# A change to a kernel

A Trainium2 kernel in raw Bass for eight cores. Each change is traced through the code before it is run; then its result is given, and at the end why.

## The inputs

From the reference program:

~~~python
kernel_name = 'mk_seq_postln_d1_jaxref_1024_450b25'
~~~

The reference program's inputs, by name, type and shape, before any split over the cores:

~~~text
L0_attn_input_tensor: float32 [8, 4096, 1024]
L0_attn_ln_gamma: float32 [1024]
L0_attn_ln_beta: float32 [1024]
L0_attn_W_in: float32 [1024, 4232]
L0_attn_b_in: float32 [4232]
L0_attn_A_log: float32 [8]
L0_attn_D_skip: float32 [8]
L0_attn_dt_bias: float32 [8]
L0_attn_W_out: float32 [2048, 1024]
L0_attn_b_out: float32 [1024]
L0_ffn_U1: float32 [1024, 256]
L0_ffn_V1: float32 [256, 4096]
L0_ffn_b1: float32 [4096]
L0_ffn_U2: float32 [4096, 256]
L0_ffn_V2: float32 [256, 1024]
L0_ffn_b2: float32 [1024]
~~~

## The kernel

This version passes the check below.

~~~python
import numpy as np
from contextlib import ExitStack
import concourse.bass as bass
import concourse.mybir as mybir
from concourse.bass import AP
from concourse.bass_utils import run_bass_kernel_spmd
F32 = mybir.dt.float32
I32 = mybir.dt.int32
AF = mybir.ActivationFunctionType
ALU = mybir.AluOpType
D = 1024
SEQ = 4096
HEADS = 8
T = 512
NT = SEQ // T
NC = 4
EPS = 1e-5
RING = 4
WZ, WX, WO, WU1, WVU, WV2 = 0, 8, 16, 24, 25, 33
def build_nc():
    nc = bass.Bass("TRN2", target_bir_lowering=False)
    ctx = ExitStack()
    def din(name, shape):
        return nc.dram_tensor(name, shape, F32, kind="ExternalInput")
    dx = din("x", [SEQ, D])
    dxf = din("xf", [8, 128, SEQ])
    dw = din("wst", [34, 128, 2048])
    dwbc = din("wbc", [128, 8, 128])
    dwdt = din("wdt", [128, 8, 8])
    dbz = din("bz", [128, 16])
    dbx = din("bx", [1, 2048])
    dbB = din("bB", [64, 1])
    dbC = din("bC", [64, 1])
    dbdt = din("bdt", [8, 1])
    ddtb = din("dtb", [8, 1])
    dbo = din("bo", [1, 1024])
    db1 = din("b1", [128, 32])
    db2 = din("b2", [1, 1024])
    dgam = din("gam", [128, 8])
    dbet = din("bet", [128, 8])
    dalog = din("alog", [8, 1])
    ddsk = din("dsk", [1, 8])
    dident = din("ident", [128, 128])
    dmask = din("mask", [128, 384])
    dones = din("onesc", [128, 256])
    dout = nc.dram_tensor("out", [SEQ, D], F32, kind="ExternalOutput")
    dscr = nc.dram_tensor("scr", [2, 8, T], F32, kind="Internal")
    def sb(name, *shape):
        return ctx.enter_context(nc.sbuf_tensor(name, list(shape), F32))
    uT = [sb("uT0", 128, 8, T), sb("uT1", 128, 8, T)]
    xst = [sb("xst0", 128, 1024), sb("xst1", 128, 1024)]
    r = sb("r", 128, NC, 1024)
    sz = [sb("sz0", 128, 4, T), sb("sz1", 128, 4, T)]
    xs = [sb("xs0", 128, NC, 512), sb("xs1", 128, NC, 512)]
    M = [sb("M0", 128, 2, 2, 384), sb("M1", 128, 2, 2, 384)]
    W = sb("W", 128, 2, 2, 384)
    abc = [sb("abc0", 128, 2, T), sb("abc1", 128, 2, T)]
    MV = [sb("MV0", 128, T), sb("MV1", 128, T)]
    el = [sb("el0", 128, 2), sb("el1", 128, 2)]
    Gm = sb("Gm", 128, 2, 384)
    DI = sb("DI", 128, 8, 128)
    hS = sb("hS", 128, 4, 256)
    ring = sb("ring", 128, RING, 2048)
    wbc = sb("wbcS", 128, 8, 128)
    wdt = sb("wdtS", 128, 8, 8)
    PT = sb("PT", 128, 2, T)
    Hs = [sb("Hs0", 128, T), sb("Hs1", 128, T)]
    bxb = sb("bxb", 128, 2048)
    bob = sb("bob", 128, 1024)
    b2b = sb("b2b", 128, 1024)
    BfT = sb("BfT", 64, T)
    C2 = sb("C2", 128, T)
    aT = sb("aT", 8, T)
    stk = sb("stk", 128, T)
    atm = sb("atm", 128, NC, 96)
    Btm = sb("Btm", 128, NC, 64)
    Bw = [sb("Bw0", 128, NC, 2, 64), sb("Bw1", 128, NC, 2, 64)]
    ident = sb("identS", 128, 128)
    mask = sb("maskS", 128, 384)
    ones = sb("onesS", 128, 256)
    bz = sb("bzS", 128, 16)
    b1 = sb("b1S", 128, 32)
    gam = sb("gamS", 128, 8)
    bet = sb("betS", 128, 8)
    bBs = sb("bBS", 64, 1)
    bCs = sb("bCS", 128, 1)
    bdt = sb("bdtS", 8, 1)
    dtb = sb("dtbS", 8, 1)
    Acol = sb("Acol", 8, 1)
    Dbc = sb("Dbc", 128, 8)
    bst = sb("bst", 128, NC, 2, 6)
    mv = sb("mv", 128, NC, 2)
    rs = sb("rs", 128, NC)
    nm = sb("nm", 128, NC)
    nv = sb("nv", 128, NC)
    nt = sb("nt", 128, NC)
    Wf = W[:].rearrange("p a b c -> p (a b c)")
    dtx, dtn, dtl = Wf[0:8, 0:512], Wf[0:8, 512:1024], Wf[0:8, 1024:1536]
    wT = dtl
    Rb, Mb = xst[0][:, 0:512], xst[0][:, 512:1024]
    QT = PT
    PS = ctx.enter_context(nc.psum_tensor("PS", [128, 4096], F32))
    def ps(bank, n=512, off=0, p0=0, pn=128):
        return PS[p0:p0 + pn, bank * 512 + off:bank * 512 + off + n]
    def sem(name):
        return ctx.enter_context(nc.semaphore(name))
    pe_lnb, pe_dt, pe_bc, pe_z, pe_atm, pe_btm, pe_g = (
        sem(n) for n in ("pe_lnb", "pe_dt", "pe_bc", "pe_z", "pe_atm", "pe_btm", "pe_g"))
    pe_t, pe_p, pe_h, pe_q, pe_f, pe_xs, pe_y, pe_hinc, pe_o = (
        sem(n) for n in ("pe_t", "pe_p", "pe_h", "pe_q", "pe_f", "pe_xs", "pe_y", "pe_hinc", "pe_o"))
    v_pro, v_st, v_dg, v_na, v_bc, v_a, v_stk, v_gb = (
        sem(n) for n in ("v_pro", "v_st", "v_dg", "v_na", "v_bc", "v_a", "v_stk", "v_gb"))
    v_x1T, v_e, v_mv, v_m, v_qt, v_xs, v_f, v_out, v_g, v_h, v_o, v_x1 = (
        sem(n) for n in ("v_x1T", "v_e", "v_mv", "v_m", "v_qt", "v_xs", "v_f", "v_out", "v_g", "v_h",
                         "v_o", "v_x1"))
    s_pro, s_l, s_w, s_z, s_e, s_mv, s_p, s_gelu, s_rm, s_uT = (
        sem(n) for n in ("s_pro", "s_l", "s_w", "s_z", "s_e", "s_mv", "s_p", "s_gelu", "s_rm", "s_uT"))
    g_bw, g_b2, g_u = (sem(n) for n in ("g_bw", "g_b2", "g_u"))
    d_res, d_out, d_scr, d_r, d_xf = (sem(n) for n in ("d_res", "d_out", "d_scr", "d_r", "d_xf"))
    d_xst = [sem("d_xst%d" % i) for i in range(2)]
    d_abc = [sem("d_abc%d" % i) for i in range(2)]
    d_w = [sem("d_w%d" % i) for i in range(RING)]
    n_res = 19
    stream = []
    for j in range(NT + 1):
        if j < NT:
            stream += [(WZ, pe_z, 16 * j + 2), (WZ + 1, pe_z, 16 * j + 4)]
        if j:
            stream += [(WU1, pe_p, 2 * j)]
            stream += [(WVU + g, pe_q, 32 * (j - 1) + 4 * g + 4) for g in range(8)]
            stream += [(WV2, pe_f, 4 * j)]
        if j < NT:
            stream += [(WX + i, pe_xs, 16 * j + 4) for i in range(2)]
            for q in range(1, 4):
                stream += [(WZ + 2 * q + i, pe_z, 16 * j + 4 * q + 2 * i + 2) for i in range(2)]
                stream += [(WX + 2 * q + i, pe_xs, 16 * j + 4 * q + 4) for i in range(2)]
                stream += [(WO + 2 * (q - 1) + i, pe_o, 16 * j + 4 * q) for i in range(2)]
            stream += [(WO + 6 + i, pe_o, 16 * j + 16) for i in range(2)]
    def sync_program(e):
        for dst, src in (
            (ident[:], dident.ap()), (ones[:], dones.ap()), (gam[:], dgam.ap()), (bet[:], dbet.ap()),
            (wdt[:], dwdt.ap()), (wbc[:], dwbc.ap()), (bz[:], dbz.ap()), (bBs[:], dbB.ap()),
            (bCs[0:64], dbC.ap()), (bCs[64:128], dbC.ap()), (bdt[:], dbdt.ap()), (dtb[:], ddtb.ap()),
            (Acol[:], dalog.ap()), (Dbc[:], AP(ddsk, 0, [[0, 128], [1, 8]])), (mask[:], dmask.ap()),
            (bxb[:], AP(dbx, 0, [[0, 128], [1, 2048]])), (bob[:], AP(dbo, 0, [[0, 128], [1, 1024]])),
            (b2b[:], AP(db2, 0, [[0, 128], [1, 1024]])), (b1[:], db1.ap()),
        ):
            e.dma_start(out=dst, in_=src).then_inc(d_res, 16)
        for n, (place, _, _) in enumerate(stream):
            if n >= RING:
                _, done, count = stream[n - RING]
                e.wait_ge(done, count)
            e.dma_start(out=ring[:, n % RING], in_=AP(dw, place * 128 * 2048, [[2048, 128], [1, 2048]])).then_inc(
                d_w[n % RING], 16)
        e.wait_ge(d_out, 16 * NC * NT)
    def tensor_program(e):
        taken = 0
        def slot():
            nonlocal taken
            n = taken
            taken += 1
            e.wait_ge(d_w[n % RING], 16 * (n // RING + 1))
            return ring[:, n % RING]
        def ln_broadcast(j):
            e.wait_ge(v_dg, j + 1)
            if j:
                e.wait_ge(v_h, 8 * (j - 1) + 2)
            e.matmul(ps(6), ones[:, 0:128], Wf[:, 0:512], start=True, stop=True)
            e.matmul(ps(7), ones[:, 0:128], Wf[:, 512:1024], start=True, stop=True).then_inc(pe_lnb, 1)
        def dt_and_bc(j):
            e.wait_ge(s_uT, 8 * j + 8)
            if j:
                e.wait_ge(v_h, 8 * j)
            for k in range(8):
                mm = e.matmul(ps(6, pn=8), wdt[:, k, :], uT[j % 2][:, k, :], start=(k == 0), stop=(k == 7))
            mm.then_inc(pe_dt, 1)
            for k in range(8):
                mm = e.matmul(ps(7), wbc[:, k, :], uT[j % 2][:, k, :], start=(k == 0), stop=(k == 7))
            mm.then_inc(pe_bc, 1)
        def z_group(j, q):
            for i in range(4):
                n = 16 * j + 4 * q + i
                if i % 2 == 0:
                    w = slot()
                if i >= 2:
                    e.wait_ge(s_z, n - 1)
                elif q == 0 and j:
                    e.wait_ge(v_o, 16 * (j - 1) + 15)
                elif q == 1 and j:
                    e.wait_ge(v_f, 4 * (j - 1) + 3)
                elif q == 1:
                    e.wait_ge(s_z, n - 1)
                elif q >= 2:
                    e.wait_ge(v_o, 16 * j + 4 * (q - 2) + 3)
                for k in range(8):
                    o = (i % 2) * 1024 + k * 128
                    mm = e.matmul(ps(i % 2), w[:, o:o + 128], uT[j % 2][:, k, :], start=(k == 0), stop=(k == 7))
                mm.then_inc(pe_z, 1)
        def chain(j):
            e.wait_ge(v_bc, j + 1)
            if j:
                e.wait_ge(v_g, 8 * j)
            for c in range(NC):
                mm = e.transpose(ps(4, 64, c * 64), BfT[:, c * 128:(c + 1) * 128], ident[0:64, 0:64])
            mm.then_inc(pe_btm, 1)
            for b in range(2):
                bank = 7 if b == 0 else 5
                s0, s1, te = b * 256, b * 256 + 128, b * 256 + 256
                e.matmul(ps(bank, 256), BfT[:, s0:s1], C2[0:64, s0:te], start=True, stop=True)
                mm = e.matmul(ps(bank, 128, 256), BfT[:, s1:te], C2[0:64, s1:te], start=True, stop=True)
            mm.then_inc(pe_g, 1)
            e.wait_ge(v_stk, j + 1)
            for c in range(NC):
                mm = e.transpose(ps(6, 96, c * 96), stk[0:96, c * 128:(c + 1) * 128], ident[0:96, 0:96])
            mm.then_inc(pe_atm, 1)
        def ffn(j):
            x1T = uT[j % 2]
            e.wait_ge(v_x1, 4 * j + 4)
            for f in range(8):
                if f >= 4:
                    e.wait_ge(v_x1T, 8 * j + f - 3)
                elif f < 2 and j + 1 < NT:
                    e.wait_ge(s_z, 16 * (j + 1) + 3 + f)
                for c in range(NC):
                    mm = e.transpose(ps(f % 4, 128, c * 128), r[:, c, f * 128:(f + 1) * 128], ident[:])
                mm.then_inc(pe_t, 1)
            w = slot()
            if j + 1 < NT:
                e.wait_ge(v_gb, j + 2)
            for mt in range(2):
                for k in range(8):
                    e.wait_ge(v_x1T, 8 * j + k + 1)
                    o = k * 256 + mt * 128
                    mm = e.matmul(ps(4 + mt), w[:, o:o + 128], x1T[:, k, :], start=(k == 0), stop=(k == 7))
                mm.then_inc(pe_p, 1)
            e.wait_ge(s_p, 2 * j + 2)
            ws = {}
            def hidden(m):
                if m % 4 == 0:
                    ws[m // 4] = slot()
                if m >= 4:
                    e.wait_ge(s_gelu, 32 * j + m - 3)
                for k in range(2):
                    o = (m % 4) * 256 + k * 128
                    mm = e.matmul(ps(m % 4), ws[m // 4][:, o:o + 128], PT[:, k, :], start=(k == 0), stop=(k == 1))
                mm.then_inc(pe_h, 1)
            def second(m):
                e.wait_ge(s_gelu, 32 * j + m + 1)
                for mt in range(2):
                    o = 1024 + (m % 4) * 256 + mt * 128
                    mm = e.matmul(ps(6 + mt), ws[m // 4][:, o:o + 128], Hs[m % 2][:], start=(m == 0), stop=(m == 31))
                mm.then_inc(pe_q, 1)
            hidden(0)
            for m in range(1, 32):
                hidden(m)
                second(m - 1)
            second(31)
        def ffn_out(j, w):
            e.wait_ge(v_qt, j + 1)
            for c in range(NC):
                if c >= 2:
                    e.wait_ge(v_f, 4 * j + c - 1)
                for n2 in range(2):
                    for k2 in range(2):
                        o = k2 * 1024 + n2 * 512
                        mm = e.matmul(ps((0 if c % 2 == 0 else 4) + n2), QT[:, k2, c * 128:(c + 1) * 128],
                                      w[:, o:o + 512], start=(k2 == 0), stop=(k2 == 1))
                mm.then_inc(pe_f, 1)
        def x_chunk(j, q, c, w):
            n = 16 * j + 4 * q + c
            if c >= 2:
                e.wait_ge(v_xs, n - 1)
            elif q == 1:
                e.wait_ge(v_xs, n - 1)
            elif q >= 2:
                e.wait_ge(v_o, 16 * j + 4 * (q - 2) + 4)
            for k in range(8):
                o = (k % 4) * 512
                mm = e.matmul(ps(2 + c % 2), uT[j % 2][:, k, c * 128:(c + 1) * 128], w[k // 4][:, o:o + 512],
                              start=(k == 0), stop=(k == 7))
            mm.then_inc(pe_xs, 1)
        def x_group(j, q):
            w = [slot(), slot()]
            for c in range(NC):
                x_chunk(j, q, c, w)
        def ssm(j, q, b):
            n = 8 * j + 2 * q + b
            X, m, ts = xs[q % 2], M[q % 2], slice(b * 256, (b + 1) * 256)
            e.wait_ge(v_xs, 16 * j + 4 * q + 2 * b + 2)
            e.wait_ge(v_m, n + 1)
            if n % 8:
                e.wait_ge(v_g, n)
            elif j:
                e.wait_ge(v_f, 4 * j)
            else:
                e.wait_ge(v_gb, 1)
            for hh in range(2):
                for pt in range(2):
                    pc = slice(hh * 256 + pt * 128, hh * 256 + (pt + 1) * 128)
                    e.matmul(ps(4 + hh, 256, pt * 256), X[:, 2 * b, pc], m[:, b, hh, 0:256],
                             start=(pt == 0), stop=False, skip_group_check=True)
                    e.matmul(ps(4 + hh, 128, pt * 256 + 128), X[:, 2 * b + 1, pc], m[:, b, hh, 256:384],
                             start=False, stop=False, skip_group_check=True)
            e.wait_ge(v_mv, 4 * j + q + 1)
            if n:
                e.wait_ge(v_h, n)
            for pt in range(2):
                for hh in range(2):
                    hp = slice(hh * 64, (hh + 1) * 64)
                    mm = e.matmul(ps(4 + hh, 256, pt * 256), hS[hp, q, pt * 128:(pt + 1) * 128], MV[q % 2][hp, ts],
                                  start=False, stop=True, skip_group_check=True)
            mm.then_inc(pe_y, 1)
            e.wait_ge(g_bw, 4 * j + q + 1)
            if q == 0 and b == 0 and j:
                e.wait_ge(v_qt, j)
            if q == 1 and b == 0 and j + 1 < NT:
                e.wait_ge(s_rm, j + 2)
            for s in range(2):
                for hh in range(2):
                    mm = e.matmul(ps(6, 256, 0, hh * 64, 64), Bw[q % 2][:, 2 * b + s, hh, :],
                                  X[:, 2 * b + s, hh * 256:(hh + 1) * 256], start=(s == 0), stop=(s == 1))
            mm.then_inc(pe_hinc, 1)
        def o_group(j, q):
            w = [slot(), slot()]
            for c in range(NC):
                n = 16 * j + 4 * q + c
                e.wait_ge(v_g, 8 * j + 2 * q + c // 2 + 1)
                if c >= 2:
                    e.wait_ge(v_o, n - 1)
                elif q == 3:
                    e.wait_ge(v_o, n - 1)
                elif c == 0:
                    e.wait_ge(s_z, 16 * j + 4 * (q + 1) + 4)
                else:
                    e.wait_ge(v_xs, 16 * j + 4 * (q + 1) + 4)
                for n2 in range(2):
                    for kk in range(4):
                        o = (kk % 2) * 1024 + n2 * 512
                        mm = e.matmul(ps(2 * (c % 2) + n2), sz[q % 2][:, kk, c * 128:(c + 1) * 128],
                                      w[kk // 2][:, o:o + 512], start=(kk == 0), stop=(kk == 3))
                mm.then_inc(pe_o, 1)
        e.wait_ge(d_res, 16 * n_res)
        ln_broadcast(0)
        for j in range(NT + 1):
            if j < NT:
                dt_and_bc(j)
                z_group(j, 0)
                chain(j)
            if j:
                ffn(j - 1)
                w2 = slot()
            if j < NT:
                w = [slot(), slot()]
                x_chunk(j, 0, 0, w)
                x_chunk(j, 0, 1, w)
            if j:
                ffn_out(j - 1, w2)
            if j < NT:
                x_chunk(j, 0, 2, w)
                x_chunk(j, 0, 3, w)
                z_group(j, 1)
                ssm(j, 0, 0)
                x_group(j, 1)
                ssm(j, 0, 1)
                o_group(j, 0)
                z_group(j, 2)
                if j + 1 < NT:
                    ln_broadcast(j + 1)
                ssm(j, 1, 0)
                x_group(j, 2)
                ssm(j, 1, 1)
                o_group(j, 1)
                z_group(j, 3)
                ssm(j, 2, 0)
                x_group(j, 3)
                ssm(j, 2, 1)
                ssm(j, 3, 0)
                o_group(j, 2)
                ssm(j, 3, 1)
                o_group(j, 3)
    def vector_program(e):
        e.wait_ge(d_res, 16 * n_res)
        e.memset(hS[:], 0.0)
        e.memset(stk[:], 0.0)
        for h in range(HEADS):
            e.tensor_scalar_mul(DI[:, h, :], ident[:], Dbc[:, h:h + 1])
        e.tensor_add(bdt[:], bdt[:], dtb[:])
        e.wait_ge(s_pro, 1)
        e.tensor_scalar_mul(Acol[:], Acol[:], -1.0)
        def rsqrt(cs):
            e.drain()
            e.tensor_scalar(nv[:, cs], mv[:, cs, 1], EPS, None, ALU.add)
            e.drain()
            e.tensor_scalar(rs[:, cs].bitcast(I32), nv[:, cs].bitcast(I32), -0.5, float(0x5F3759DF), ALU.mult, ALU.add)
            e.tensor_scalar_mul(nv[:, cs], nv[:, cs], -0.5)
            e.drain()
            for _ in range(4):
                e.tensor_tensor(nt[:, cs], rs[:, cs], rs[:, cs], ALU.mult)
                e.drain()
                e.tensor_tensor(nt[:, cs], nt[:, cs], nv[:, cs], ALU.mult)
                e.drain()
                e.scalar_tensor_tensor(rs[:, cs], nt[:, cs], 1.5, rs[:, cs], ALU.add, ALU.mult)
                e.drain()
        def moments(c, src):
            for i in range(2):
                e.bn_stats(bst[:, c, i, :], src[:, i * 512:(i + 1) * 512])
            e.drain()
            e.bn_aggr(mv[:, c, :], bst[:, c, :, :].rearrange("p a b -> p (a b)"))
            rsqrt(slice(c, c + 1))
        def normalise(c, done):
            e.drain()
            e.tensor_scalar(r[:, c, :], r[:, c, :], mv[:, c, 0:1], rs[:, c:c + 1],
                            ALU.subtract, ALU.mult).then_inc(done, 1)
        def ln1(j):
            for c in range(NC):
                e.wait_ge(d_xst[c % 2], 16 * (2 * j + c // 2 + 1))
                for i in range(2):
                    st = e.bn_stats(bst[:, c, i, :], xst[c % 2][:, i * 512:(i + 1) * 512])
                st.then_inc(v_st, 1)
            e.drain()
            for c in range(NC):
                e.bn_aggr(mv[:, c, :], bst[:, c, :, :].rearrange("p a b -> p (a b)"))
            rsqrt(slice(0, NC))
            e.scalar_tensor_tensor(nm[:], mv[:, :, 0], -1.0, rs[:], ALU.mult, ALU.mult)
            e.drain()
            for c in range(NC):
                e.tensor_scalar_mul(Wf[:, c * 128:(c + 1) * 128], ident[:], rs[:, c:c + 1])
            for c in range(NC):
                dg = e.tensor_scalar_mul(Wf[:, 512 + c * 128:512 + (c + 1) * 128], ident[:], nm[:, c:c + 1])
            dg.then_inc(v_dg, 1)
        def steps(j):
            e.wait_ge(pe_dt, j + 1)
            if j == 0:
                e.wait_ge(pe_lnb, 1)
            e.drain()
            e.tensor_scalar(dtx, ps(6, pn=8), bdt[:], None, ALU.add)
            e.drain()
            e.scalar_tensor_tensor(dtn, dtx, -1.0, dtx, ALU.mult, ALU.min).then_inc(v_na, 1)
            e.wait_ge(pe_bc, j + 1)
            e.tensor_scalar(BfT[:], ps(7, p0=0, pn=64), bBs[:], None, ALU.add)
            e.tensor_scalar(C2[64:128, :], ps(7, p0=64, pn=64), bCs[64:128], None, ALU.add)
            e.tensor_scalar(C2[0:64, :], ps(7, p0=64, pn=64), bCs[64:128], None, ALU.add).then_inc(v_bc, 1)
            e.wait_ge(s_l, j + 1)
            e.scalar_tensor_tensor(stk[0:8, :], dtx, 0.0, dtl, ALU.max, ALU.add)
            e.drain()
            e.tensor_scalar(dtn, stk[0:8, :], Acol[:], None, ALU.mult)
            e.drain()
            if j:
                e.wait_ge(d_scr, 16 * j)
            for b in range(2):
                bs = slice(b * 256, (b + 1) * 256)
                sc = e.tensor_tensor_scan(aT[:, bs], dtn[:, bs], ones[0:8], 0.0, ALU.add, ALU.mult)
            sc.then_inc(v_a, 1)
            e.drain()
            e.tensor_copy(stk[32:40, :], aT[:])
            e.wait_ge(s_w, j + 1)
            e.tensor_tensor(stk[64:72, :], wT, stk[0:8, :], ALU.mult).then_inc(v_stk, 1)
        def columns(j):
            e.wait_ge(pe_btm, j + 1)
            if j:
                e.wait_ge(g_bw, 4 * j)
            e.tensor_copy(Btm[:], ps(4, 256).rearrange("p (a b) -> p a b", a=NC))
            e.wait_ge(pe_g, j + 1)
            e.tensor_tensor(Gm[:, 0, :], ps(7, 384), mask[:], ALU.mult)
            e.tensor_tensor(Gm[:, 1, :], ps(5, 384), mask[:], ALU.mult)
            e.wait_ge(pe_atm, j + 1)
            e.tensor_copy(atm[:], ps(6, 384).rearrange("p (a b) -> p a b", a=NC))
            e.drain().then_inc(v_gb, 1)
        def masks(j, q):
            n = 4 * j + q
            m = M[q % 2]
            e.wait_ge(d_abc[q % 2], 16 * (n // 2 + 1))
            if n >= 2:
                e.wait_ge(pe_y, 2 * n - 2)
            for b in range(2):
                for hh in range(2):
                    h, t0 = 2 * q + hh, b * 256
                    e.tensor_scalar(m[:, b, hh, 0:256], abc[q % 2][:, hh, t0:t0 + 256],
                                    atm[:, 2 * b, 32 + h:33 + h], 0.0, ALU.subtract, ALU.min)
                    dif = e.tensor_scalar(m[:, b, hh, 256:384], abc[q % 2][:, hh, t0 + 128:t0 + 256],
                                          atm[:, 2 * b + 1, 32 + h:33 + h], 0.0, ALU.subtract, ALU.min)
            dif.then_inc(v_e, 1)
            if q == 2 and j + 1 < NT:
                e.wait_ge(pe_lnb, j + 2)
            for b in range(2):
                for hh in range(2):
                    h = 2 * q + hh
                    d0, d1 = atm[:, 2 * b, h:h + 1], atm[:, 2 * b + 1, h:h + 1]
                    e.scalar_tensor_tensor(W[:, b, hh, 0:128], Gm[:, b, 0:128], d0, DI[:, h, :], ALU.mult, ALU.add)
                    e.tensor_scalar_mul(W[:, b, hh, 128:256], Gm[:, b, 128:256], d0)
                    e.scalar_tensor_tensor(W[:, b, hh, 256:384], Gm[:, b, 256:384], d1, DI[:, h, :],
                                           ALU.mult, ALU.add)
            e.wait_ge(s_mv, n + 1)
            e.tensor_copy(el[q % 2][:], MV[q % 2][:, 255:512:256])
            e.drain()
            e.tensor_tensor(MV[q % 2][:], MV[q % 2][:], C2[:], ALU.mult).then_inc(v_mv, 1)
            e.drain()
            e.wait_ge(s_e, n + 1)
            for b in range(2):
                e.tensor_tensor(m[:, b], m[:, b], W[:, b], ALU.mult).then_inc(v_m, 1)
        def xs_out(j, q, c):
            n = 16 * j + 4 * q + c
            e.wait_ge(pe_xs, n + 1)
            if c == 0 and 4 * j + q >= 2:
                e.wait_ge(pe_hinc, 2 * (4 * j + q) - 2)
            e.tensor_tensor(xs[q % 2][:, c, :], ps(2 + c % 2), bxb[:, q * 512:(q + 1) * 512],
                            ALU.add).then_inc(v_xs, 1)
        def gate(j, q, b):
            n = 8 * j + 2 * q + b
            ts = slice(b * 256, (b + 1) * 256)
            e.wait_ge(pe_y, n + 1)
            e.wait_ge(s_z, 16 * j + 4 * q + 4)
            e.tensor_tensor(sz[q % 2][:, :, ts], PS[:, 2048:3072].rearrange("p (a b) -> p a b", a=4),
                            sz[q % 2][:, :, ts], ALU.mult).then_inc(v_g, 1)
            e.wait_ge(pe_hinc, n + 1)
            e.scalar_tensor_tensor(hS[:, q, :], hS[:, q, :], el[q % 2][:, b:b + 1], ps(6, 256),
                                   ALU.mult, ALU.add).then_inc(v_h, 1)
        def residual(j):
            e.wait_ge(d_r, 16 * (j + 1))
            for c in range(NC):
                e.scalar_tensor_tensor(r[:, c, :], r[:, c, :], 2.0, bob[:], ALU.mult, ALU.add)
            e.drain()
        def o_out(j, q, c):
            e.wait_ge(pe_o, 16 * j + 4 * q + c + 1)
            e.tensor_tensor(r[:, c, :], PS[:, 2 * (c % 2) * 512:2 * (c % 2) * 512 + 1024], r[:, c, :],
                            ALU.add).then_inc(v_o, 1)
        ln1(0)
        for j in range(NT + 1):
            if j < NT:
                steps(j)
                columns(j)
            if j:
                for f in range(8):
                    e.wait_ge(pe_t, 8 * (j - 1) + f + 1)
                    e.tensor_copy(uT[(j - 1) % 2][:, f, :], ps(f % 4)).then_inc(v_x1T, 1)
            if j < NT:
                masks(j, 0)
            if j:
                e.wait_ge(pe_q, 32 * j)
                e.tensor_copy(QT[:, 0, :], ps(6))
                e.tensor_copy(QT[:, 1, :], ps(7))
                e.drain().then_inc(v_qt, 1)
            if j < NT:
                xs_out(j, 0, 0)
                xs_out(j, 0, 1)
            if j:
                for c in range(NC):
                    e.wait_ge(pe_f, 4 * (j - 1) + c + 1)
                    e.wait_ge(g_b2, 4 * (j - 1) + c + 1)
                    b0 = 0 if c % 2 == 0 else 2048
                    e.tensor_tensor(r[:, c, :], PS[:, b0:b0 + 1024], r[:, c, :], ALU.add).then_inc(v_f, 1)
                    e.drain()
                    moments(c, r[:, c, :])
                    normalise(c, v_out)
            if j < NT:
                xs_out(j, 0, 2)
                xs_out(j, 0, 3)
                gate(j, 0, 0)
                masks(j, 1)
                for c in range(NC):
                    xs_out(j, 1, c)
                gate(j, 0, 1)
                residual(j)
                for c in range(NC):
                    o_out(j, 0, c)
                if j + 1 < NT:
                    ln1(j + 1)
                gate(j, 1, 0)
                masks(j, 2)
                for c in range(NC):
                    xs_out(j, 2, c)
                gate(j, 1, 1)
                e.drain()
                for c in range(NC):
                    o_out(j, 1, c)
                gate(j, 2, 0)
                masks(j, 3)
                for c in range(NC):
                    xs_out(j, 3, c)
                gate(j, 2, 1)
                gate(j, 3, 0)
                e.drain()
                for c in range(NC):
                    o_out(j, 2, c)
                gate(j, 3, 1)
                e.drain()
                for c in range(NC):
                    o_out(j, 3, c)
                    e.drain()
                    moments(c, r[:, c, :])
                    normalise(c, v_x1)
    def scalar_program(e):
        def ln_copies(j):
            e.wait_ge(pe_lnb, j + 1)
            e.activation(Rb, ps(6), AF.Identity)
            e.activation(Mb, ps(7), AF.Identity).then_inc(s_rm, 1)
        def affine(j):
            for f in range(8):
                e.wait_ge(g_u, 8 * j + f + 1)
                e.activation(uT[j % 2][:, f, :], uT[j % 2][:, f, :], AF.Identity, scale=gam[:, f:f + 1],
                             bias=bet[:, f:f + 1]).then_inc(s_uT, 1)
        def silu(j, q):
            for i in range(4):
                ft = 4 * q + i
                e.wait_ge(pe_z, 16 * j + ft + 1)
                e.activation(sz[q % 2][:, i, :], ps(i % 2), AF.Silu, bias=bz[:, ft:ft + 1]).then_inc(s_z, 1)
        def exps(j, q):
            n = 4 * j + q
            e.wait_ge(d_abc[q % 2], 16 * (n // 2 + 1))
            if n >= 2:
                e.wait_ge(pe_y, 2 * n - 2)
            for hh in range(2):
                hp = slice(hh * 64, (hh + 1) * 64)
                mvx = e.activation(MV[q % 2][hp, :], abc[q % 2][hp, hh, :], AF.Exp)
            mvx.then_inc(s_mv, 1)
            e.wait_ge(v_e, n + 1)
            mf = M[q % 2][:].rearrange("p a b c -> p (a b c)")
            e.activation(mf, mf, AF.Exp).then_inc(s_e, 1)
        e.wait_ge(d_res, 16 * n_res)
        e.activation(Acol[:], Acol[:], AF.Exp).then_inc(s_pro, 1)
        ln_copies(0)
        affine(0)
        for j in range(NT + 1):
            if j < NT:
                e.wait_ge(v_na, j + 1)
                e.activation(dtl, dtn, AF.Exp)
                e.drain()
                e.activation(dtl, dtl, AF.Ln, bias=ones[0:8, 0:1]).then_inc(s_l, 1)
                e.wait_ge(v_a, j + 1)
                for b in range(2):
                    bs = slice(b * 256, (b + 1) * 256)
                    wx = e.activation(wT[:, bs], aT[:, bs], AF.Exp, scale=-1.0,
                                      bias=aT[:, b * 256 + 255:b * 256 + 256])
                wx.then_inc(s_w, 1)
                silu(j, 0)
                exps(j, 0)
            if j:
                for mt in range(2):
                    e.wait_ge(pe_p, 2 * (j - 1) + mt + 1)
                    e.activation(PT[:, mt, :], ps(4 + mt), AF.Identity).then_inc(s_p, 1)
                for m in range(32):
                    n = 32 * (j - 1) + m
                    e.wait_ge(pe_h, n + 1)
                    if n >= 2:
                        e.wait_ge(pe_q, n - 1)
                    e.activation(Hs[m % 2][:], ps(m % 4), AF.Gelu_apprx_tanh, bias=b1[:, m:m + 1]).then_inc(s_gelu, 1)
            if j < NT:
                silu(j, 1)
                exps(j, 1)
                silu(j, 2)
                if j + 1 < NT:
                    ln_copies(j + 1)
                exps(j, 2)
                silu(j, 3)
                exps(j, 3)
                if j + 1 < NT:
                    affine(j + 1)
    def gpsimd_program(e):
        def load_rows(j, c):
            if c < 2 and j:
                e.wait_ge(v_st, 4 * (j - 1) + c + 3)
                e.wait_ge(g_u, 8 * j)
            elif c >= 2:
                e.wait_ge(v_st, 4 * j + c - 1)
            e.dma_start(out=xst[c % 2][:], in_=AP(dx, (j * T + c * 128) * D, [[D, 128], [1, D]])).then_inc(
                d_xst[c % 2], 16)
        def load_features(j):
            if j >= 2:
                e.wait_ge(pe_p, 2 * (j - 1))
            e.dma_start(out=uT[j % 2][:], in_=AP(dxf, j * T, [[SEQ, 128], [128 * SEQ, 8], [1, T]])).then_inc(d_xf, 16)
        def scaled(j):
            e.wait_ge(s_rm, j + 1)
            e.wait_ge(d_xf, 16 * (j + 1))
            u = uT[j % 2]
            for f in range(8):
                e.tensor_tensor(u[:, f, :], u[:, f, :], Rb, ALU.mult)
            e.drain()
            for f in range(8):
                e.tensor_tensor(u[:, f, :], u[:, f, :], Mb, ALU.add).then_inc(g_u, 1)
        def spread(j, q):
            n = 4 * j + q
            if n >= 2:
                e.wait_ge(v_e, n - 1)
                e.wait_ge(s_mv, n - 1)
            e.dma_start(out=abc[q % 2][:], in_=AP(dscr, (j % 2) * 8 * T + 2 * q * T, [[0, 128], [T, 2], [1, T]])).then_inc(
                d_abc[q % 2], 16)
        def weighted_b(j, q):
            n = 4 * j + q
            if q == 0:
                e.wait_ge(v_gb, j + 1)
            if n >= 2:
                e.wait_ge(pe_hinc, 2 * n - 2)
            for c in range(NC):
                for hh in range(2):
                    h = 64 + 2 * q + hh
                    bw = e.tensor_scalar(Bw[q % 2][:, c, hh, :], Btm[:, c, :], atm[:, c, h:h + 1], None, ALU.mult)
            bw.then_inc(g_bw, 1)
        for c in range(2):
            load_rows(0, c)
        load_features(0)
        for c in range(2, 4):
            load_rows(0, c)
        scaled(0)
        for j in range(NT + 1):
            if j < NT:
                e.wait_ge(v_a, j + 1)
                e.dma_start(out=dscr.ap()[j % 2], in_=aT[:]).then_inc(d_scr, 16)
                e.wait_ge(d_scr, 16 * (j + 1))
                spread(j, 0)
                spread(j, 1)
                weighted_b(j, 0)
            if j:
                e.wait_ge(pe_t, 8 * j)
                for c in range(NC):
                    e.tensor_tensor(r[:, c, :], r[:, c, :], b2b[:], ALU.add).then_inc(g_b2, 1)
            if j + 1 < NT:
                load_features(j + 1)
            if j < NT:
                weighted_b(j, 1)
            if j:
                for c in range(NC):
                    e.wait_ge(v_out, 4 * (j - 1) + c + 1)
                    e.dma_start(out=AP(dout, ((j - 1) * T + c * 128) * D, [[D, 128], [1, D]]),
                                in_=r[:, c, :]).then_inc(d_out, 16)
            if j < NT:
                if j:
                    e.wait_ge(d_out, 16 * NC * j)
                e.dma_start(out=r[:], in_=AP(dx, j * T * D, [[D, 128], [128 * D, NC], [1, D]])).then_inc(d_r, 16)
                if j + 1 < NT:
                    load_rows(j + 1, 0)
                    load_rows(j + 1, 1)
                spread(j, 2)
                weighted_b(j, 2)
                if j + 1 < NT:
                    load_rows(j + 1, 2)
                    load_rows(j + 1, 3)
                spread(j, 3)
                if j + 1 < NT:
                    scaled(j + 1)
                weighted_b(j, 3)
    with nc.Block("mamba_ffn", no_gpsimd_drain=True) as B:
        B.tensor(tensor_program)
        B.vector(vector_program)
        B.scalar(scalar_program)
        B.sync(sync_program)
        B.gpsimd(gpsimd_program)
    ctx.close()
    return nc
def _prep_shared(L0_attn_W_in, L0_attn_b_in, L0_attn_A_log, L0_attn_D_skip,
                 L0_attn_dt_bias, L0_attn_W_out, L0_attn_b_out, L0_attn_ln_gamma,
                 L0_attn_ln_beta, L0_ffn_U1, L0_ffn_V1, L0_ffn_b1, L0_ffn_U2,
                 L0_ffn_V2, L0_ffn_b2):
    f = lambda a: np.asarray(a, np.float32)
    c = np.ascontiguousarray
    W, b = f(L0_attn_W_in), f(L0_attn_b_in)
    m = {}
    wz = W[:, 0:2048].reshape(8, 128, 8, 2, 128).transpose(2, 1, 3, 0, 4).reshape(8, 128, 2048)
    wx = W[:, 2048:4096].reshape(2, 4, 128, 4, 512).transpose(3, 0, 2, 1, 4).reshape(8, 128, 2048)
    wo = f(L0_attn_W_out).reshape(8, 2, 128, 1024).transpose(0, 2, 1, 3).reshape(8, 128, 2048)
    u1 = f(L0_ffn_U1).reshape(8, 128, 256).transpose(1, 0, 2).reshape(1, 128, 2048)
    v1 = f(L0_ffn_V1).reshape(2, 128, 8, 4, 128).transpose(2, 1, 3, 0, 4).reshape(8, 128, 1024)
    u2 = f(L0_ffn_U2).reshape(8, 4, 128, 256).transpose(0, 2, 1, 3).reshape(8, 128, 1024)
    v2 = f(L0_ffn_V2).reshape(2, 128, 1024).transpose(1, 0, 2).reshape(1, 128, 2048)
    m["wst"] = c(np.concatenate([wz, wx, wo, u1, np.concatenate([v1, u2], axis=2), v2], axis=0))
    m["wbc"] = c(W[:, 4096:4224].reshape(8, 128, 128).transpose(1, 0, 2))
    m["wdt"] = c(W[:, 4224:4232].reshape(8, 128, 8).transpose(1, 0, 2))
    m["bz"] = c(b[0:2048].reshape(16, 128).T)
    m["bx"] = c(b[2048:4096].reshape(1, 2048))
    m["bB"] = c(b[4096:4160].reshape(64, 1))
    m["bC"] = c(b[4160:4224].reshape(64, 1))
    m["bdt"] = c(b[4224:4232].reshape(8, 1))
    m["dtb"] = c(f(L0_attn_dt_bias).reshape(8, 1))
    m["bo"] = c(f(L0_attn_b_out).reshape(1, 1024))
    m["b1"] = c(f(L0_ffn_b1).reshape(32, 128).T)
    m["b2"] = c(f(L0_ffn_b2).reshape(1, 1024))
    m["gam"] = c(f(L0_attn_ln_gamma).reshape(8, 128).T)
    m["bet"] = c(f(L0_attn_ln_beta).reshape(8, 128).T)
    m["alog"] = c(f(L0_attn_A_log).reshape(8, 1))
    m["dsk"] = c(f(L0_attn_D_skip).reshape(1, 8))
    m["ident"] = np.eye(128, dtype=np.float32)
    tri = np.triu(np.ones((128, 128), np.float32))
    m["mask"] = c(np.concatenate([tri, np.ones((128, 128), np.float32), tri], axis=1))
    m["onesc"] = np.ones((128, 256), np.float32)
    return m
def kernel(L0_attn_input_tensor, L0_attn_ln_gamma, L0_attn_ln_beta, L0_attn_W_in,
           L0_attn_b_in, L0_attn_A_log, L0_attn_D_skip, L0_attn_dt_bias,
           L0_attn_W_out, L0_attn_b_out, L0_ffn_U1, L0_ffn_V1, L0_ffn_b1,
           L0_ffn_U2, L0_ffn_V2, L0_ffn_b2):
    x = np.ascontiguousarray(np.asarray(L0_attn_input_tensor, np.float32))
    shared = _prep_shared(L0_attn_W_in, L0_attn_b_in, L0_attn_A_log,
                          L0_attn_D_skip, L0_attn_dt_bias, L0_attn_W_out,
                          L0_attn_b_out, L0_attn_ln_gamma, L0_attn_ln_beta,
                          L0_ffn_U1, L0_ffn_V1, L0_ffn_b1, L0_ffn_U2,
                          L0_ffn_V2, L0_ffn_b2)
    nc = build_nc()
    in_maps = []
    for i in range(8):
        im = dict(shared)
        im["x"] = np.ascontiguousarray(x[i])
        im["xf"] = np.ascontiguousarray(x[i].T).reshape(8, 128, SEQ)
        in_maps.append(im)
    res = run_bass_kernel_spmd(nc, in_maps, core_ids=list(range(8)))
    out = np.stack([np.asarray(r["out"], np.float32) for r in res.results])
    return out
~~~

## The check

Each version is built for the chip and then run in the instruction-level simulator with its race detector on. The run must end, and the outputs must be finite and agree with the reference within bounds. A version can fail by a data race, a semaphore race, a deadlock, NaN or inf, wrong values, a read of memory that it has not written, or a refusal by the build. The simulator fills memory that was never written with NaN and refuses most reads of bytes that still belong to an earlier tile. The race detector takes semaphore waits and drains, with what follows from them, as order. Queue order serves between TensorE's matmuls and transposes, except in the row-tile case below; on another engine it does not order a compute instruction's write after an earlier compute instruction's read, whatever the distance. It also counts as data races, when nothing orders them, two engines on one PSUM bank and 32-partition quadrant, reads included; two matmuls from different row tiles of one tiling mode into one bank and quadrant; and two Pool instructions in which different Q7 cores both read or both write the same 16 partitions, the cores being counted from each operand's start partition. A wait on an engine's compute instruction covers its earlier compute instructions. Most reads of SBUF or PSUM bytes last written under another tensor's name are refused, padding included.

## Change 1, to the kernel above

~~~diff
--- before.py
+++ after.py
@@ -108,6 +108,7 @@
         sem(n) for n in ("pe_lnb", "pe_dt", "pe_bc", "pe_z", "pe_atm", "pe_btm", "pe_g"))
     pe_t, pe_p, pe_h, pe_q, pe_f, pe_xs, pe_y, pe_hinc, pe_o = (
         sem(n) for n in ("pe_t", "pe_p", "pe_h", "pe_q", "pe_f", "pe_xs", "pe_y", "pe_hinc", "pe_o"))
+    v_u = sem("v_u")
     v_pro, v_st, v_dg, v_na, v_bc, v_a, v_stk, v_gb = (
         sem(n) for n in ("v_pro", "v_st", "v_dg", "v_na", "v_bc", "v_a", "v_stk", "v_gb"))
     v_x1T, v_e, v_mv, v_m, v_qt, v_xs, v_f, v_out, v_g, v_h, v_o, v_x1 = (
@@ -120,7 +121,8 @@
     d_xst = [sem("d_xst%d" % i) for i in range(2)]
     d_abc = [sem("d_abc%d" % i) for i in range(2)]
     d_w = [sem("d_w%d" % i) for i in range(RING)]
-    n_res = 19
+    d_late = sem("d_late")
+    n_res, n_late = 12, 6
     stream = []
     for j in range(NT + 1):
         if j < NT:
@@ -139,14 +141,18 @@
     def sync_program(e):
         for dst, src in (
             (ident[:], dident.ap()), (ones[:], dones.ap()), (gam[:], dgam.ap()), (bet[:], dbet.ap()),
-            (wdt[:], dwdt.ap()), (wbc[:], dwbc.ap()), (bz[:], dbz.ap()), (bBs[:], dbB.ap()),
-            (bCs[0:64], dbC.ap()), (bCs[64:128], dbC.ap()), (bdt[:], dbdt.ap()), (dtb[:], ddtb.ap()),
-            (Acol[:], dalog.ap()), (Dbc[:], AP(ddsk, 0, [[0, 128], [1, 8]])), (mask[:], dmask.ap()),
-            (bxb[:], AP(dbx, 0, [[0, 128], [1, 2048]])), (bob[:], AP(dbo, 0, [[0, 128], [1, 1024]])),
-            (b2b[:], AP(db2, 0, [[0, 128], [1, 1024]])), (b1[:], db1.ap()),
+            (wdt[:], dwdt.ap()), (wbc[:], dwbc.ap()), (bdt[:], dbdt.ap()), (dtb[:], ddtb.ap()),
+            (Acol[:], dalog.ap()), (bBs[:], dbB.ap()), (bCs[64:128], dbC.ap()), (bz[:], dbz.ap()),
         ):
             e.dma_start(out=dst, in_=src).then_inc(d_res, 16)
         for n, (place, _, _) in enumerate(stream):
+            if n == RING:
+                for dst, src in (
+                    (mask[:], dmask.ap()), (Dbc[:], AP(ddsk, 0, [[0, 128], [1, 8]])),
+                    (bxb[:], AP(dbx, 0, [[0, 128], [1, 2048]])), (bob[:], AP(dbo, 0, [[0, 128], [1, 1024]])),
+                    (b2b[:], AP(db2, 0, [[0, 128], [1, 1024]])), (b1[:], db1.ap()),
+                ):
+                    e.dma_start(out=dst, in_=src).then_inc(d_late, 16)
             if n >= RING:
                 _, done, count = stream[n - RING]
                 e.wait_ge(done, count)
@@ -379,14 +385,8 @@
                 ssm(j, 3, 1)
                 o_group(j, 3)
     def vector_program(e):
-        e.wait_ge(d_res, 16 * n_res)
         e.memset(hS[:], 0.0)
         e.memset(stk[:], 0.0)
-        for h in range(HEADS):
-            e.tensor_scalar_mul(DI[:, h, :], ident[:], Dbc[:, h:h + 1])
-        e.tensor_add(bdt[:], bdt[:], dtb[:])
-        e.wait_ge(s_pro, 1)
-        e.tensor_scalar_mul(Acol[:], Acol[:], -1.0)
         def rsqrt(cs):
             e.drain()
             e.tensor_scalar(nv[:, cs], mv[:, cs, 1], EPS, None, ALU.add)
@@ -413,16 +413,24 @@
                             ALU.subtract, ALU.mult).then_inc(done, 1)
         def ln1(j):
             for c in range(NC):
-                e.wait_ge(d_xst[c % 2], 16 * (2 * j + c // 2 + 1))
+                if j:
+                    e.wait_ge(d_xst[c % 2], 16 * (2 * (j - 1) + c // 2 + 1))
+                    rows = xst[c % 2][:]
+                else:
+                    e.wait_ge(d_r, 16 * (c + 1))
+                    rows = r[:, c, :]
                 for i in range(2):
-                    st = e.bn_stats(bst[:, c, i, :], xst[c % 2][:, i * 512:(i + 1) * 512])
-                st.then_inc(v_st, 1)
+                    st = e.bn_stats(bst[:, c, i, :], rows[:, i * 512:(i + 1) * 512])
+                if j:
+                    st.then_inc(v_st, 1)
             e.drain()
             for c in range(NC):
                 e.bn_aggr(mv[:, c, :], bst[:, c, :, :].rearrange("p a b -> p (a b)"))
             rsqrt(slice(0, NC))
             e.scalar_tensor_tensor(nm[:], mv[:, :, 0], -1.0, rs[:], ALU.mult, ALU.mult)
             e.drain()
+            if j == 0:
+                e.wait_ge(d_res, 16 * n_res)
             for c in range(NC):
                 e.tensor_scalar_mul(Wf[:, c * 128:(c + 1) * 128], ident[:], rs[:, c:c + 1])
             for c in range(NC):
@@ -456,6 +464,8 @@
             e.wait_ge(s_w, j + 1)
             e.tensor_tensor(stk[64:72, :], wT, stk[0:8, :], ALU.mult).then_inc(v_stk, 1)
         def columns(j):
+            if j == 0:
+                e.wait_ge(d_late, 16 * n_late)
             e.wait_ge(pe_btm, j + 1)
             if j:
                 e.wait_ge(g_bw, 4 * j)
@@ -465,6 +475,9 @@
             e.tensor_tensor(Gm[:, 1, :], ps(5, 384), mask[:], ALU.mult)
             e.wait_ge(pe_atm, j + 1)
             e.tensor_copy(atm[:], ps(6, 384).rearrange("p (a b) -> p a b", a=NC))
+            if j == 0:
+                for h in range(HEADS):
+                    e.tensor_scalar_mul(DI[:, h, :], ident[:], Dbc[:, h:h + 1])
             e.drain().then_inc(v_gb, 1)
         def masks(j, q):
             n = 4 * j + q
@@ -516,7 +529,7 @@
             e.scalar_tensor_tensor(hS[:, q, :], hS[:, q, :], el[q % 2][:, b:b + 1], ps(6, 256),
                                    ALU.mult, ALU.add).then_inc(v_h, 1)
         def residual(j):
-            e.wait_ge(d_r, 16 * (j + 1))
+            e.wait_ge(d_r, 16 * (j + NC))
             for c in range(NC):
                 e.scalar_tensor_tensor(r[:, c, :], r[:, c, :], 2.0, bob[:], ALU.mult, ALU.add)
             e.drain()
@@ -525,6 +538,15 @@
             e.tensor_tensor(r[:, c, :], PS[:, 2 * (c % 2) * 512:2 * (c % 2) * 512 + 1024], r[:, c, :],
                             ALU.add).then_inc(v_o, 1)
         ln1(0)
+        e.tensor_add(bdt[:], bdt[:], dtb[:])
+        e.wait_ge(s_pro, 1)
+        e.tensor_scalar_mul(Acol[:], Acol[:], -1.0)
+        e.wait_ge(s_rm, 1)
+        e.wait_ge(d_xf, 16)
+        for f in range(4, 8):
+            e.tensor_tensor(uT[0][:, f, :], uT[0][:, f, :], Rb, ALU.mult)
+            e.drain()
+            e.tensor_tensor(uT[0][:, f, :], uT[0][:, f, :], Mb, ALU.add).then_inc(v_u, 1)
         for j in range(NT + 1):
             if j < NT:
                 steps(j)
@@ -595,8 +617,11 @@
             e.activation(Rb, ps(6), AF.Identity)
             e.activation(Mb, ps(7), AF.Identity).then_inc(s_rm, 1)
         def affine(j):
-            for f in range(8):
-                e.wait_ge(g_u, 8 * j + f + 1)
+            for f in ((4, 0, 5, 6, 1, 7, 2, 3) if j == 0 else range(8)):
+                if j == 0 and f >= 4:
+                    e.wait_ge(v_u, f - 3)
+                else:
+                    e.wait_ge(g_u, max(8 * j - 4, 0) + f + 1)
                 e.activation(uT[j % 2][:, f, :], uT[j % 2][:, f, :], AF.Identity, scale=gam[:, f:f + 1],
                              bias=bet[:, f:f + 1]).then_inc(s_uT, 1)
         def silu(j, q):
@@ -616,6 +641,7 @@
             e.wait_ge(v_e, n + 1)
             mf = M[q % 2][:].rearrange("p a b c -> p (a b c)")
             e.activation(mf, mf, AF.Exp).then_inc(s_e, 1)
+        e.dma_start(out=uT[0][:], in_=AP(dxf, 0, [[SEQ, 128], [128 * SEQ, 8], [1, T]])).then_inc(d_xf, 16)
         e.wait_ge(d_res, 16 * n_res)
         e.activation(Acol[:], Acol[:], AF.Exp).then_inc(s_pro, 1)
         ln_copies(0)
@@ -657,11 +683,15 @@
                     affine(j + 1)
     def gpsimd_program(e):
         def load_rows(j, c):
-            if c < 2 and j:
-                e.wait_ge(v_st, 4 * (j - 1) + c + 3)
-                e.wait_ge(g_u, 8 * j)
+            if c < 2:
+                if j > 1:
+                    e.wait_ge(v_st, 4 * (j - 2) + c + 3)
+                    e.wait_ge(g_u, 8 * (j - 1) + 4)
+                else:
+                    e.wait_ge(g_u, 4)
+                    e.wait_ge(v_u, 4)
             elif c >= 2:
-                e.wait_ge(v_st, 4 * j + c - 1)
+                e.wait_ge(v_st, 4 * (j - 1) + c - 1)
             e.dma_start(out=xst[c % 2][:], in_=AP(dx, (j * T + c * 128) * D, [[D, 128], [1, D]])).then_inc(
                 d_xst[c % 2], 16)
         def load_features(j):
@@ -672,10 +702,10 @@
             e.wait_ge(s_rm, j + 1)
             e.wait_ge(d_xf, 16 * (j + 1))
             u = uT[j % 2]
-            for f in range(8):
+            for f in range(8 if j else 4):
                 e.tensor_tensor(u[:, f, :], u[:, f, :], Rb, ALU.mult)
             e.drain()
-            for f in range(8):
+            for f in range(8 if j else 4):
                 e.tensor_tensor(u[:, f, :], u[:, f, :], Mb, ALU.add).then_inc(g_u, 1)
         def spread(j, q):
             n = 4 * j + q
@@ -695,11 +725,8 @@
                     h = 64 + 2 * q + hh
                     bw = e.tensor_scalar(Bw[q % 2][:, c, hh, :], Btm[:, c, :], atm[:, c, h:h + 1], None, ALU.mult)
             bw.then_inc(g_bw, 1)
-        for c in range(2):
-            load_rows(0, c)
-        load_features(0)
-        for c in range(2, 4):
-            load_rows(0, c)
+        for c in range(NC):
+            e.dma_start(out=r[:, c, :], in_=AP(dx, c * 128 * D, [[D, 128], [1, D]])).then_inc(d_r, 16)
         scaled(0)
         for j in range(NT + 1):
             if j < NT:
@@ -725,7 +752,7 @@
             if j < NT:
                 if j:
                     e.wait_ge(d_out, 16 * NC * j)
-                e.dma_start(out=r[:], in_=AP(dx, j * T * D, [[D, 128], [128 * D, NC], [1, D]])).then_inc(d_r, 16)
+                    e.dma_start(out=r[:], in_=AP(dx, j * T * D, [[D, 128], [128 * D, NC], [1, D]])).then_inc(d_r, 16)
                 if j + 1 < NT:
                     load_rows(j + 1, 0)
                     load_rows(j + 1, 1)
~~~

### Trace

1. Hunks in order.
- Semaphores: `v_u` and `d_late` are added; `n_res` goes from 19 to 12 and `n_late` is 6.
- Sync queue: 12 constants are loaded on `d_res`; mask, Dbc, bxb, bob, b2b and b1 move to `n == RING` on `d_late`; the load of `bCs[0:64]` is gone.
- Vector prologue: the `d_res` wait, the DI products, the bdt add and the Acol negation leave the head.
- `ln1`: for j=0 it reads `r` on `d_r`; for j>0 it reads `xst` with shifted counts; the `d_res` wait sits before the ident products.
- `columns(0)`: gains the `d_late` wait and the DI build. `residual` waits `16 * (j + NC)`.
- After `ln1(0)`: Vector now does bdt, Acol and features 4..7 of `uT[0]`, counted on `v_u`.
- `affine`: new order and counts. The Scalar queue loads `uT[0]` on `d_xf`.
- Pool: `load_rows` counts shift, `scaled(0)` does four features, four DMAs fill `r` on `d_r`, and the old `r` load runs only for j>0.

2. Constant counts. The first list holds ident, ones, gam, bet, wdt, wbc, bdt, dtb, Acol, bBs, bCs[64:128] and bz, which is 12. The late list holds 6. Both waits ask for the whole total, 192 and 96, so no partial count is used there. `bCs[0:64]` has no reader: both C2 instructions pass `bCs[64:128]`.

3. Do readers of late constants run early? mask and Dbc are read in `columns(0)` after its `d_late` wait, and bxb and bob later on the same engine. b2b is read on Pool after `e.wait_ge(pe_t, 8 * j)`; those transposes follow `e.wait_ge(v_x1, 4 * j + 4)`, which Vector raises after the late wait. b1 is read on Scalar after `pe_h`, behind the same `v_x1`. The late DMAs are issued before the first ring wait, at n=4, so nothing they need can block them.

4. Vector prologue. The hS and stk memsets touch no loaded bytes. bdt and Acol are changed after `ln1(0)` has waited for `d_res`, and Acol also after `s_pro`. `steps(0)` drains before reading them. DI is written before `e.drain().then_inc(v_gb, 1)` and read in `masks` after that drain.

5. Could the prologue deadlock? Vector raises `v_dg` before waiting for `s_pro` and `s_rm`. Scalar raises `s_pro` after `d_res`, then waits `pe_lnb`, which PE raises after `v_dg`. Scalar then raises `s_rm`, Pool and Vector run their halves, and `affine(0)` follows. There is no cycle.

6. Split features. Pool takes f=0..3 and Vector f=4..7 of `uT[0]`, on disjoint bytes. Both wait for `s_rm` 1 and `d_xf` 16. Vector drains between the product and the sum of one f. All inputs start at partition 0, so the quadrant rule for two SBUF inputs is met. `affine(0)` waits `v_u` 1..4 for f=4..7 and `g_u` 1..4 for f=0..3, eight increments of `s_uT` in all. At j=1 the base is 4, giving 5..12; at j=7 it is 52, giving 53..60, and Pool's total is 4 + 7*8 = 60.

7. `d_xf` has two issuers. The second increment comes from `load_features(1)`, issued by Pool only after `scaled(0)` waited for 16. The first load has therefore landed fully before the second can add, and Vector's wait for 16 has one meaning.

8. `load_rows` at j=1, c<2: `g_u` 4 and `v_u` 4 cover both readers of Rb and Mb in `xst[0]`, and `xst[1]` had no earlier use. c=2 waits `v_st` 1, c=3 waits 2, the first stats of `ln1(1)`. At j=2, c=0 waits `v_st` 3 and `g_u` 12; at j=7, `v_st` 23 and `g_u` 52. Each names the matching read. `d_xst` in `ln1(1)` asks 16 for c=0,1 and 32 for c=2,3; the second load on a semaphore is issued after `v_st`, which follows the first wait.

9. Now `d_r` at j=0. Pool runs `for c in range(NC): e.dma_start(out=r[:, c, :], ...).then_inc(d_r, 16)` with no wait between the four DMAs. Vector runs `e.wait_ge(d_r, 16 * (c + 1))` and reads `r[:, c, :]`: at c=0 it asks 16, at c=1 32, at c=2 48, at c=3 64. Does 16 mean that chunk 0 landed? The Trainium skill's DMA page says each of the engines posts its own +1 and finishes independently, and that two DMAs in flight on one semaphore can let the wait pass before the first has fully landed. One engine may already have posted for chunks 0 and 1 while another has posted nothing for chunk 0, and 16 is still reached.

10. Does any other order help? The four share the Pool queue, but the same page denies completion order across the 16 engines, and a shared queue is no substitute for the full count. There is no other wait before `bn_stats(bst[:, 0, 0, :], rows[...])`. Only c=3, at 64, is a whole total. The waits for 16, 32 and 48 can each be met by increments of later DMAs. The other shared-count waits differ: step 2 uses totals, step 7 has one in flight.

11. `residual`: at j=0 it asks 64, the full total; at j=1 it asks 80, with one DMA issued after `d_out`; at j=7 it asks 176. These are sound, and the chunk layout in `r` agrees with the whole-tile load.

12. Weighing. Shapes, counts of `v_u`, `g_u`, `v_st` and `d_xst`, and the late constants all hold. The fault is the set of partial waits on `d_r` in `ln1(0)`, where increments of four concurrent DMAs can satisfy one threshold. It is met at the start, before any other candidate. The same hole leaves `r` reads unordered with the DMA writes, but the ambiguous wait names it first. The remaining doubt is whether the detector takes DMAs of one Pool queue as completing in order. The forecast is a semaphore race.

Verdict before the run: it fails with a semaphore race (chance of passing: 22 in 100).

### Result

The version failed with a semaphore race.

~~~text
SemaphoreRace: DVE (I-7839) waits for semaphore $153 d_r >= 16, which can be met by Pool (I-15104) (incremented it to 16) and also by Pool (I-15107) (incremented it to 64): on hardware the wait may pass after either.
~~~

## Trying a fix

Step 9 found it: the `d_r >= 16` wait of `ln1(0)` can be met by Pool's I-15104, raising `d_r` to 16, or by I-15107, raising it to 64. Separate semaphores per chunk supply unambiguous totals and keep the chunk-wise statistics; `residual` is recounted.

~~~diff
--- before.py
+++ after.py
@@ -123,4 +123,5 @@
     d_w = [sem("d_w%d" % i) for i in range(RING)]
     d_late = sem("d_late")
+    d_row = [sem("d_row%d" % i) for i in range(NC)]
     n_res, n_late = 12, 6
     stream = []
@@ -418,5 +419,5 @@
                     rows = xst[c % 2][:]
                 else:
-                    e.wait_ge(d_r, 16 * (c + 1))
+                    e.wait_ge(d_row[c], 16)
                     rows = r[:, c, :]
                 for i in range(2):
@@ -530,5 +531,6 @@
                                    ALU.mult, ALU.add).then_inc(v_h, 1)
         def residual(j):
-            e.wait_ge(d_r, 16 * (j + NC))
+            if j:
+                e.wait_ge(d_r, 16 * j)
             for c in range(NC):
                 e.scalar_tensor_tensor(r[:, c, :], r[:, c, :], 2.0, bob[:], ALU.mult, ALU.add)
@@ -727,5 +729,5 @@
             bw.then_inc(g_bw, 1)
         for c in range(NC):
-            e.dma_start(out=r[:, c, :], in_=AP(dx, c * 128 * D, [[D, 128], [1, D]])).then_inc(d_r, 16)
+            e.dma_start(out=r[:, c, :], in_=AP(dx, c * 128 * D, [[D, 128], [1, D]])).then_inc(d_row[c], 16)
         scaled(0)
         for j in range(NT + 1):
~~~

Each `d_row` semaphore gets one DMA, so 16 has one meaning. Vector has passed all four waits before `residual(0)`. For j from 1, `d_r` receives one increment per block, each after the previous rows were consumed, so `16 * j` is exact. Four semaphores are added, which the 256 on the core, of which some are reserved, should hold. The remaining risk is a second fault hidden by the early stop; the counts of `v_u`, `g_u` and `v_st` recheck cleanly. Chance of passing: 88 in 100.

The patched version stopped with an error in the simulator.

~~~text
RuntimeError: Attempt to update semaphore #154 d_xf in software dma but it must start at 0 and instead its value is 16
~~~

### A second try, on top of the first

The message about `d_r` is gone, and another fault that it hid now shows. The simulator refuses an update of `d_xf` by a software DMA because its value is 16, not 0. Change 1 put the first feature load, `e.dma_start(out=uT[0][:], ...)`, on the Scalar queue with `then_inc(d_xf, 16)`. Pool's first DMA on `d_xf` is `load_features(1)`, issued after `scaled(0)` waited for 16, so it finds 16. The Trainium skill's DMA page asks for a dedicated semaphore that is 0 at its first DMA use. A repair can give the Scalar load its own semaphore, used by both its waiters, and lower Pool's later counts by one load. This keeps the early Scalar load. The other DMA semaphores each have one issuing engine.

~~~diff
--- before.py
+++ after.py
@@ -124,4 +124,5 @@
     d_late = sem("d_late")
     d_row = [sem("d_row%d" % i) for i in range(NC)]
+    d_u0 = sem("d_u0")
     n_res, n_late = 12, 6
     stream = []
@@ -545,5 +546,5 @@
         e.tensor_scalar_mul(Acol[:], Acol[:], -1.0)
         e.wait_ge(s_rm, 1)
-        e.wait_ge(d_xf, 16)
+        e.wait_ge(d_u0, 16)
         for f in range(4, 8):
             e.tensor_tensor(uT[0][:, f, :], uT[0][:, f, :], Rb, ALU.mult)
@@ -644,5 +645,5 @@
             mf = M[q % 2][:].rearrange("p a b c -> p (a b c)")
             e.activation(mf, mf, AF.Exp).then_inc(s_e, 1)
-        e.dma_start(out=uT[0][:], in_=AP(dxf, 0, [[SEQ, 128], [128 * SEQ, 8], [1, T]])).then_inc(d_xf, 16)
+        e.dma_start(out=uT[0][:], in_=AP(dxf, 0, [[SEQ, 128], [128 * SEQ, 8], [1, T]])).then_inc(d_u0, 16)
         e.wait_ge(d_res, 16 * n_res)
         e.activation(Acol[:], Acol[:], AF.Exp).then_inc(s_pro, 1)
@@ -703,5 +704,8 @@
         def scaled(j):
             e.wait_ge(s_rm, j + 1)
-            e.wait_ge(d_xf, 16 * (j + 1))
+            if j:
+                e.wait_ge(d_xf, 16 * j)
+            else:
+                e.wait_ge(d_u0, 16)
             u = uT[j % 2]
             for f in range(8 if j else 4):
~~~

`d_xf` is now raised by Pool alone and stands at 0 when `load_features(1)` is issued. `scaled(j)` then asks for j loads of 16, and each later load is issued after the previous wait, so the counts have one meaning. `d_u0` has one DMA, one total and two waiters. One more semaphore is taken. The remaining risk is a further fault past this early stop, since the loop over blocks may not have been simulated yet. Chance of passing: 89 in 100.

The patched version passed the check.

The pass confirms `d_row` and `d_u0` together, though the patched version was not run on a chip; the first try alone only shows that the `d_r` race is gone. It cures both faults: each wait asks the full count of its own load, and Pool alone raises `d_xf`. The chunk-wise statistics and the early Scalar load stay; five semaphores are spent. The printed code shows no other DMA semaphore with two issuing engines.

## Why change 1 failed

Two rules decide it. A partial count on a semaphore with several DMAs in flight names no particular DMA; the message shows this, and the Trainium skill's DMA page gives the reason: a load's engines post their +1s independently. Before the change, `ln1(0)` took its rows on `d_xst`, with one load in flight on each semaphore. Each `d_r` load filled all of `r`, and from j=1 on it was issued behind a wait for `d_out`, so only one was in flight.

The second rule is that a semaphore must be 0 when a software DMA first updates it. The second run applies it to the first software DMA on a semaphore that the Scalar queue had already raised. Before the change, every `d_xf` load came from Pool, so the first one found 0. That the counts are ordered does not meet this rule.

A chip could be harmed by the first fault: `bn_stats` could read rows of `r` that have not landed. That page reports stale reads of this kind on trn2; for this kernel it is not run.

The trace in hindsight. The forecast was right. Step 9 decided it, and step 10 correctly refused queue order as completion order. Recounted: 12 early and 6 late constants; `g_u` base 52 at j=7 and total 60; `v_st` 23 at j=7, c=0; `residual` 64, 80 and 176. The result settles step 12's doubt: the checker does not take DMAs of one Pool queue as completing in order. Step 7 saw the two issuers of `d_xf` and rightly found its waits unambiguous, but it stopped there: the second run refused Pool's DMA on a semaphore that already stood at 16. Step 12 therefore called the set of partial waits the fault when there were two. The first try's forecast repeated the gap, rechecking `v_u`, `g_u` and `v_st` but not `d_xf`. No step rested on left-out lines.

To carry over. When one load is split into several that a reader consumes piece by piece, check that each partial wait has its own semaphore, or that only one load on the shared semaphore is in flight. When a load moves to another engine's queue, check also that its semaphore still stands at 0 when a software DMA first updates it; a load on another queue that raised it earlier breaks this, even where the counts are ordered.
